# A change to a kernel

A Trainium2 kernel in raw Bass. Each change is traced through the code before it is run; then its result is given, and at the end why.

## The inputs

From the reference program:

~~~python
kernel_name = 'mk_decoder_preln_d1_seqx_r8_495d3c'
~~~

The reference program's inputs, by name, type and shape:

~~~text
x: float32 [4, 256, 256]
ctx_512: float32 [4, 256, 64]
L0_attn_Wqkv: float32 [768, 256]
L0_attn_Wout: float32 [256, 256]
L0_xattn_Wq: float32 [64, 64]
L0_xattn_Wk: float32 [64, 64]
L0_xattn_gamma_raw: float32 []
L0_ffn_gate_w: float32 [256, 64]
L0_ffn_bias: float32 [64]
L0_ffn_w_gate: float32 [64, 256, 96]
L0_ffn_w_up: float32 [64, 256, 96]
L0_ffn_w_down: float32 [64, 96, 256]
L0_ffn_ws_gate: float32 [256, 96]
L0_ffn_ws_up: float32 [256, 96]
L0_ffn_ws_down: float32 [96, 256]
~~~

## The kernel

This version passes the check below. Parts that the changes do not touch are left out, as marked.

~~~python
from contextlib import ExitStack
import numpy as np
import concourse.bass as bass
from concourse import mybir
F32 = mybir.dt.float32
BF16 = mybir.dt.bfloat16
I32 = mybir.dt.int32
ALU = mybir.AluOpType
ACT = mybir.ActivationFunctionType
AX = mybir.AxisListType.X
P = 128
B, S, E = 4, 256, 256
T = B * S
NT = T // P
TPB = S // P
H, D = 16, 16
# ... lines 17 to 19 left out
NE, KE, FF = 64, 6, 96
NG, KG = 8, 4
CAP = 2 * (2 * 128 * KE // NE)
CP = 64
SCALE = 2.5
NP = NE // 2
EPG = 8
PPG = EPG // 2
NSM = NE // EPG
# ... lines 29 to 41 stand in the diff
PIECES = [(t, slice(0, E)) for t in range(NT - 1)] + [(NT - 1, slice(0, E // 2)), (NT - 1, slice(E // 2, E))]
NQ = 4
NS = NP - NQ
WARM_IN, WARM = 10, 30
EPS = 1e-5
NEG = -1e30
TERMS_Q = (0, 0, 0, 1, 1, 2)
TERMS_K = (0, 1, 2, 0, 1, 0)
KT = len(TERMS_Q) * D
HPC = P // D
STEPS = [(step[:-1] if step[0] not in "FGZ" else step[0], int(step[-1] if step[0] not in "FGZ" else step[1:])) for step in """
    A1a0 X00 A1a1 X10 A1b0 A1c0 A2a0 A1d0 A1b1 A2b0 A2c0 A2d0 A1c1 X20 A2a1 A2b1 F2 A1a2 A2c1 F28 MT0 A2d1 U00 U10 A1d1
    F3 U20 A1b2 F1 A1c2 F11 U30 U40 A1a3 A1d2 U50 A2a2 MS0 MT1 F13 A2b2 U01 A2c2 A1b3 A2d2 F12 U11 A1c3 A2a3 U21 F5 U31
    ME0 F3 U41 A2b3 F2 A2c3 U51 MS1 A2d3 F6 ME1 F3 A1d3 MT2 F8 D1b0 R0 D1a0 U02 D1c0 F3 U12 D1d0 F4 U22 D1e0 F6 D1a1 U32
    D20 F2 U42 F3 U52 ME2 MS2 MT3 F8 U03 F6 D1b1 D1c1 G9 D3a0 D3b0 U13 V0 G18 U23 F4 D1d1 D1e1 U33 D1a2 G1 F3 U43 P0 D21
    G3 U53 G6 MS3 G44 ME3 D1b2 F1 G47 MT4 F18 G8 D3a1 G17 F9 G25 F7 G16 F32 D1c2 F8 G2 F36 G9 F24 G7 F38 G13 F34 G2 F12
    Z2 F6 G3 F58 G3 F16 G17 F7 G38 F9 G7 F9 G22 F8 G1 F17 G2 F25 G7 F8 G7 D3b1 F13 G20 F26 U04 G25 U14 G15 F6 G97 F25 G2
    F34 G2 F13 G11 F23 G7 Z5 G1 F15 G8 U24 G9 F4 G3 F40 Z5 F70 G6 R1 F4 G1 F21 G9 F24 G7 D1d2 F39 G3 F49 D1e2 F48 G3 F21
# ... lines 60 to 73 stand in the diff
AREAS = {"gen": [], "proj": [], "unit": [], "out": []}
USES = {"A1b": ("gen", "xnT"), "A1d": ("gen", "v"), "D1a": ("gen", "aT"), "D1d": ("gen", "onT"), "D1e": ("gen", "att"),
        "D3a": ("gen", "x3T"), "D3b": ("gen", "lg"), "X0": ("proj", "QT"), "X1": ("proj", "KT"), "A1c": ("proj", "qk"), "D1b": ("proj", "otok"),
        "P": ("gen", "pos")}
NORMS = []
for _st, _b in STEPS:
# ... lines 80 to 83 left out
        AREAS["unit"] += [("sim", 0), ("sim", 1)]
    if _st == "MT" and _b >= 1:
        AREAS["gen"] += [("mT", _b - 1)]
        AREAS["out"] += [(0, _b - 1), (1, _b - 1)]
    if _st[0] == "U":
        _n = int(_st[1])
# ... lines 90 to 96 stand in the diff
    slot_dram = nc.dram_tensor("slot_rows", [SLOTS, ROW], F32, kind="Internal").ap()
    z_dram = nc.dram_tensor("expert_rows", [T * 8, E], F32, kind="Internal").ap()
    with ExitStack() as ctx:
        def sb(name, shape, dt=F32):
            return ctx.enter_context(nc.sbuf_tensor(name, shape, dt))
        def pb(name, shape):
            return ctx.enter_context(nc.psum_tensor(name, shape, F32))
        def sem(name):
            return ctx.enter_context(nc.semaphore(name))
        res = sb("res", [P, NT, E])
        rows = sb("rows", [P, NT, ROW])
        x3 = rows[:, :, 0:E]
# ... lines 109 to 113 left out
        identf = sb("identf", [P, P])
# ... lines 115 to 121 left out
        slot_token = sb("slot_token", [P, NQ])
        row_tile = sb("row_tile", [P, NQ], I32)
        count = adj[:, 0:T // S, :].rearrange("p t s -> p (t s)")
# ... lines 125 to 138 left out
        ARENA = 31744
        arena = sb("arena", [P, ARENA])
        at = {"attention": 0, "moe": 0}
        def cut(phase, *shape, dt=F32):
            n = int(np.prod(shape))
            words = n if dt != BF16 else (n + 1) // 2
            a = arena[:, at[phase]:at[phase] + words]
            at[phase] += words
            if dt != F32:
                a = a.bitcast(dt)
            names = "abcde"[:len(shape)]
            if len(shape) > 1:
                a = a.rearrange(f"p ({' '.join(names)}) -> p {' '.join(names)}",
                                **{k: v for k, v in zip(names[1:], shape[1:])})
            return a
        AT = "attention"
# ... lines 155 to 179 left out
        otok = cut(AT, TPB, E)
# ... lines 181 to 188 left out
        MO = "moe"
# ... lines 190 to 206 left out
        kept = cut(MO, NT, NE)
        goal = cut(MO, NT, NE)
        rank = cut(MO, NT, NE)
        top8 = cut(MO, NT, 8)
        place = cut(MO, NT, 8, dt=I32)
        assert at[MO] <= 7680
# ... lines 213 to 219 stand in the diff
        ssh = yrow[:, 0:T // E].rearrange("p a b -> p (a b)")
        rowi = cut(MO, NP, dt=I32)
        wslot = cut(MO, NP)
        xgT = cut(MO, 2, 2, 2, P)
        act = cut(MO, 2, 2, FF)
# ... lines 225 to 231 stand in the diff
        proj = pb("proj", [P, 1024])
        gen = pb("gen", [P, 512])
        outp = pb("outp", [P, 512])
        tail_area = [unit[:, 0, 0:512], unit[:, 0, 512:1024], unit[:, 1, 0:512], unit[:, 1, 512:1024],
                     proj[:, 0:512], proj[:, 512:1024], gen, outp]
        genb = gen[:, :].bitcast(BF16)
        x_in = [sem(f"x_in{b}") for b in range(B)]
        ctx_in, gamma_in, rope_in, wqkv_in, wo_in, moe_in = (sem(n) for n in ("ctx_in", "gamma_in", "rope_in", "wqkv_in", "wo_in", "moe_in"))
        stack_in = [sem(f"stack_in{b}") for b in range(B)]
        blank_out = sem("blank_out")
        placed = [sem(f"placed{k}") for k in range(KE)]
# ... lines 243 to 248 stand in the diff
        dve_step, act_step, pool_step = sem("dve_step"), sem("act_step"), sem("pool_step")
        full = {a: sem(f"{a}_full") for a in AREAS}
        free = {"gen": sem("gen_free"), "proj": sem("proj_free"), "out": sem("out_free"),
                "unit": [sem("unit_free0"), sem("unit_free1")]}
        ident_ready, pads_ready, const_ready, order_ready, pick_ready, moe_pads = (
            sem(n) for n in ("ident_ready", "pads_ready", "const_ready", "order_ready", "pick_ready", "moe_pads"))
        zero_ready, ones_ready = sem("zero_ready"), sem("ones_ready")
        gamma_sig, gamma_ready, vaug_ready = sem("gamma_sig"), sem("gamma_ready"), sem("vaug_ready")
        var_ready, norm_ready, spread_ready = sem("var_ready"), sem("norm_ready"), sem("spread_ready")
        xn_ready, shuffled, sin_done, roped, part0, rest_ready, part1, part2 = (
            sem(n) for n in ("xn_ready", "shuffled", "sin_done", "roped", "part0", "rest_ready", "part1", "part2"))
        shift_ready, sim_ready, adj_row = (sem(n) for n in ("shift_ready", "sim_ready", "adj_row"))
        x3_ready = sem("x3_ready")
        sel_ready, place_ready = sem("sel_ready"), sem("place_ready")
        sh_act = sem("sh_act")
        index_ready = sem("index_ready")
        xt_full, xt_free, gu_full, act_ready, hid_ready, ht_full, ht_free, y_full, y_free = (
            sem(n) for n in ("xt_full", "xt_free", "gu_full", "act_ready", "hid_ready", "ht_full", "ht_free",
                             "y_full", "y_free"))
        fin_ready, count_ready, hot_ready, last_full = (
            sem(n) for n in ("fin_ready", "count_ready", "hot_ready", "last_full"))
        rest_added = sem("rest_added")
        def filled(eng, area, name):
            eng.wait_ge(full[area], nth(area, name) + 1)
        def emptied(eng, area, name):
            n = nth(area, name)
            if area == "unit":
                eng.wait_ge(free["unit"][n % 2], n // 2 + 1)
            else:
                eng.wait_ge(free[area], n + 1)
# ... lines 279 to 286 left out
            return ring2[:, s - RA, 0:8 * FF].rearrange("p (e c n) -> p e c n", e=2, c=2)
        def down_weights(p):
            s = p % RP
            return ring_dn[:, s] if s < RA else ring2[:, s - RA, 8 * FF:].rearrange("p (e n) -> p e n", e=2)
        def probs_at(key):
# ... lines 292 to 298 stand in the diff
            xv = x.rearrange("(t p) e -> p t e", p=P)
            sp.dma_start(ctxs[0:DC, :], ctxT).then_inc(ctx_in, 16)
            sp.dma_start(wx[0:DC, :, 0:DC], wxT.rearrange("a k n -> k a n")).then_inc(ctx_in, 16)
            sp.dma_start(res[:, 0:TPB, :], xv[:, 0:TPB, :]).then_inc(x_in[0], 16)
            sp.dma_start(wqkv, wqkvT.rearrange("(c p) n -> p c n", p=P)).then_inc(wqkv_in, 16)
            sp.dma_start(cosb, cosT).then_inc(rope_in, 16)
            sp.dma_start(sinb, sinT).then_inc(rope_in, 16)
            sp.dma_start(gam[:, 0:1], gamma.to_broadcast((P, 1))).then_inc(gamma_in, 16)
            for b in range(1, B):
                sp.dma_start(res[:, TPB * b:TPB * b + TPB, :], xv[:, TPB * b:TPB * b + TPB, :]).then_inc(x_in[b], 16)
            sp.dma_start(wo, woT.rearrange("(c p) n -> p c n", p=P)).then_inc(wo_in, 16)
            sp.dma_start(gatew[:, :, :], gate_w.rearrange("(c p) n -> p c n", p=P)).then_inc(moe_in, 16)
            sp.dma_start(wsgu[:, :, :], ws_gu.rearrange("(c p) n -> p c n", p=P)).then_inc(moe_in, 16)
            sp.dma_start(wsdn[:, :], ws_dn).then_inc(moe_in, 16)
            sp.dma_start(biasb[:, :], bias.to_broadcast((P, NE))).then_inc(moe_in, 16)
            def ring_fill(p):
                sp.dma_start(gate_up_weights(p).rearrange("p e c n -> p (e c n)"), w_gu[p]).then_inc(ring_in[p % RP], 16)
                sp.dma_start(down_weights(p)[0:FF].rearrange("p e n -> p (e n)"), w_dn[p]).then_inc(ring_in[p % RP], 16)
            def stack(b, j):
                sp.wait_ge((part0, part1, part2)[j], b + 1)
                for a, dst, terms in ((0, qst, TERMS_Q), (1, kst, TERMS_K)):
                    src = parts[b % 2][:, j, 2 * a:2 * a + 2, :].rearrange("p c s -> p (c s)")
                    for n, term in enumerate(terms):
# ... lines 322 to 328 stand in the diff
                        filled(sp, "unit", (T_UNITS[-1], b - 3))
                    for j in range(3):
                        stack(b, j)
                    if b == B - 1:
                        sp.wait_ge(zero_ready, 1)
                        sp.dma_start(slot_dram.rearrange("(a p) w -> p a w", p=P), blank[:, :].unsqueeze(1).broadcast_to((P, SLOTS // P, ROW))).then_inc(blank_out, 16)
                        zv = z_dram.rearrange("(t p k) n -> t p k n", p=P, k=8)
                        for t in range(NT):
                            sp.dma_start(zv[t, :, 0:KE, :], zero[:, :].unsqueeze(1).broadcast_to((P, KE, E))).then_inc(z_zeroed, 16)
                if (stage, b) == ("D3a", 1):
                    filled(sp, "unit", (T_UNITS[-1], 2))
                    sp.wait_ge(adj_row, B)
                if (stage, b) == ("D3a", B - 1):
# ... lines 342 to 354 stand in the diff
            ov = out.rearrange("(t p) e -> t p e", p=P)
            def rows_in(i):
                t, cols = PIECES[i]
                sp.dma_start(zin[:, i % NZ, :, cols], zv[t, :, 0:KE, cols]).then_inc(z_in[i % NZ], 16)
            for i in range(NZ):
                rows_in(i)
            for i, (t, cols) in enumerate(PIECES):
                sp.wait_ge(fin_ready, i + 1)
                sp.dma_start(ov[t, :, cols], fin[:, i % NZ, cols]).then_inc(out_done[i % NZ], 16)
                if i + NZ < len(PIECES):
                    rows_in(i + NZ)
            for s in range(NZ):
                sp.wait_ge(out_done[s], 16 * len(range(s, len(PIECES), NZ)))
        @block.tensor
        def _(pe):
            mm = nc.tensor.matmul
            def claim(area, name):
                n = nth(area, name)
                if area == "unit":
                    if n >= 2:
                        pe.wait_ge(free["unit"][n % 2], n // 2)
                elif n >= 1:
                    pe.wait_ge(free[area], n)
            def context_projection(m):
# ... lines 379 to 384 left out
                last.then_inc(full["proj"], 1)
# ... lines 386 to 461 left out
            def units(n):
                def step(b):
                    if n == 0 and b >= 1:
                        emptied(pe, "gen", ("mT", b - 1))
                    if n == 0 and b < B:
                        pe.wait_ge(stack_in[b], 16 * 2 * len(TERMS_Q))
                    if b >= 1:
                        t_unit(b - 1, T_UNITS[n])
                    if b < B:
                        s_unit(b, S_UNITS[n])
                    if b >= 1 and n >= 3:
                        pv(b - 1, n - 3)
                return step
# ... lines 475 to 498 left out
            def project_out(b):
# ... lines 500 to 505 left out
                last.then_inc(full["gen"], 1)
            def transpose_x3(b):
                claim("gen", ("x3T", b))
                pe.wait_ge(x3_ready, b + 1)
# ... lines 510 to 512 left out
                last.then_inc(full["gen"], 1)
            def router(b):
# ... lines 515 to 521 left out
                last.then_inc(full["gen"], 1)
            def shared_in(n):
                claim("unit", ("sg", n))
                emptied(pe, "gen", ("x3T", 2 * n + 1))
                for g in range(2):
                    for c in range(2):
                        last = mm(unit_at(("sg", n))[0:FF, g * 512:(g + 1) * 512], wsgu[:, c, g * FF:(g + 1) * FF], x3T[:, c, n * 512:(n + 1) * 512], start=(c == 0), stop=(c == 1))
                last.then_inc(full["unit"], 1)
            def shared_out(n):
                area, to = (("unit", unit_at(("sd", 0))), ("proj", proj))[n]
                claim(area, ("sd", n))
                emptied(pe, "unit", ("sg", n))
                for j in range(4):
                    t = 4 * n + j
                    last = mm(to[:, j * E:(j + 1) * E], hsh[0:FF, t * P:(t + 1) * P], wsdn[:, :], start=True, stop=True)
                last.then_inc(full[area], 1)
            def positions(n):
                claim("gen", ("pos", n))
                pe.wait_ge(sel_ready, n + 1)
                pe.wait_ge(order_ready, 1)
                pe.wait_ge(pick_ready, 1)
                sf = selb.rearrange("p t e -> p (t e)")
                t0, t1 = GROUPS[n]
                for j in range(t1):
                    last = mm(gen[:, t0 * NE:t1 * NE], ones[:, :] if j else tri[:, :], sf[:, (NT - 1 - j + t0) * NE:(NT - 1 - j + t1) * NE], start=(j == 0), stop=(j == t1 - 1))
                last.then_inc(full["gen"], 1)
# ... lines 548 to 563 stand in the diff
                    pe.wait_ge(moe_pads, 1)
                pe.wait_ge(xt_free, n + 1)
                if n >= 2:
                    pe.wait_ge(hid_ready, n - 1)
                for j, p in enumerate(BUNDLES[n]):
                    pe.wait_ge(ring_in[p % RP], 32 * (p // RP + 1))
                    at = (n % 2) * 512 + j * E
                    for c in range(2):
                        for e in range(2):
                            last = mm(unit[CP * e:CP * e + CP, 1, at:at + 2 * FF], xgT[:, n % 2, j, c, CP * e:CP * (e + 1)],
                                      gate_up_weights(p)[:, e, c], start=(c == 0), stop=(c == 1), tile_position=(0, CP * e))
                last.then_inc(gu_full, 1)
            def hidden(n):
                pe.wait_ge(hid_ready, n + 1)
                if n >= 1:
                    pe.wait_ge(ht_free, n)
                for j, _ in enumerate(BUNDLES[n]):
                    last = nc.tensor.transpose(outp[0:FF, j * P:(j + 1) * P], hid[:, n % 2, j, :], identf[:, :])
                last.then_inc(ht_full, 1)
            def down(n):
                pe.wait_ge(ht_free, n + 1)
                if n >= 2:
                    pe.wait_ge(y_free, BUNDLES[n - 2][-1] + 1)
                for j, p in enumerate(BUNDLES[n]):
                    at = (n % 2) * 512 + j * E
                    for e in range(2):
                        last = mm(proj[CP * e:CP * e + CP, at:at + E], hidT[0:FF, n % 2, j, CP * e:CP * (e + 1)],
                                  down_weights(p)[0:FF, e, :], start=True, stop=True, tile_position=(0, CP * e))
                last.then_inc(y_full, 1)
# ... lines 593 to 599 stand in the diff
                if stage in run:
# ... lines 601 to 622 stand in the diff
            pe.wait_ge(hid_ready, NB)
            pe.wait_ge(ht_free, NB)
            pe.wait_ge(y_free, NP)
            for t in range(NT):
# ... lines 627 to 633 stand in the diff
            steps = [0]
            act_fn = nc.scalar.activation
            def link(ins):
                steps[0] += 1
                ins.then_inc(act_step, 1)
                sc.wait_ge(act_step, steps[0])
            def copy_ctx(name, dst):
                filled(sc, "proj", (name, 0))
                nc.scalar.copy(dst, proj[:, :]).then_inc(free["proj"], 1)
            def similarity():
                sc.wait_ge(gamma_in, 16)
                act_fn(gam[:, 1:2], gam[:, 0:1], ACT.Sigmoid).then_inc(gamma_sig, 1)
# ... lines 646 to 650 left out
            def spread(dst, src, kind, b):
                k = int(kind[2]) - 1
                sc.wait_ge(norm_ready, NORMS.index((kind, b)) + 1)
                for t in range(TPB):
                    ins = act_fn(dst[:, t, :], src[:, t, :], ACT.Identity, bias=shift[:, k, t:t + 1], scale=rstd[:, k, t:t + 1])
# ... lines 656 to 662 left out
            def mixing(b):
# ... lines 664 to 666 left out
                for t in range(TPB):
                    ins = act_fn(mix[:, t, :], adj[:, TPB * b + t, :], ACT.Identity, bias=shift[:, 1, t:t + 1], scale=gam[:, 3:4])
# ... lines 669 to 721 left out
            def scores(b):
# ... lines 723 to 725 left out
                act_fn(score[:, TPB * b:TPB * b + TPB, :], gen[:, 0:TPB * NE].rearrange("p (t e) -> p t e", t=TPB), ACT.Sigmoid).then_inc(free["gen"], 1)
            def shared_silu(n):
                filled(sc, "unit", ("sg", n))
                act_fn(ssh[0:FF, n * 512:(n + 1) * 512], unit_at(("sg", n))[0:FF, 0:512], ACT.Silu).then_inc(sh_act, 1)
            run = {"X0": lambda b: copy_ctx("QT", cq), "X1": lambda b: copy_ctx("KT", ck), "X2": lambda b: similarity(),
                   "A1a": norm1, "D2": mixing, "A1b": norm_dims, "A1d": values, "A2b": first_part, "A2d": second_part, "ME": last_outputs,
                   "D1d": output_dims, "D3a": x3_dims, "D3b": scores, **{f"U{n}": exponentials(n) for n in range(6)}}
            for stage, b in STEPS:
                if stage in run:
# ... lines 735 to 756 stand in the diff
                if 0 <= m - 3 < NB:
                    n = m - 3
                    sc.wait_ge(y_full, n + 1)
                    for j, q in enumerate(BUNDLES[n]):
                        if q >= NY:
                            sc.wait_ge(scattered[q % NY], 16 * (q // NY))
                        sc.wait_ge(index_ready, q // PPG + 1)
                        at = (n % 2) * 512 + j * E
                        act_fn(yrow[:, q % NY, :], proj[:, at:at + E], ACT.Copy, scale=wslot[:, q:q + 1]).then_inc(y_free, 1)
        @block.gpsimd
        def _(gp):
            steps = [0]
            def link(ins):
                steps[0] += 1
                ins.then_inc(pool_step, 1)
# ... lines 772 to 775 left out
            pool.affine_select(out=identf[:, :], in_=identf[:, :], compare_op=ALU.not_equal, fill=1.0,
                               base=0, pattern=[[-1, P]], channel_multiplier=1).then_inc(ident_ready, 1)
            gp.wait_ge(ident_ready, 1)
            def inverse_root(kind, b):
# ... lines 780 to 782 left out
                if b >= 1:
                    gp.wait_ge({"ln1": xn_ready, "ln2": spread_ready, "ln3": x3_ready}[kind], b)
# ... lines 785 to 792 left out
            def constants():
# ... lines 794 to 798 left out
                link(pool.affine_select(out=masks, in_=masks, compare_op=ALU.is_ge, fill=NEG, base=0,
                                        pattern=[[-1, P]], channel_multiplier=1))
                link(pool.memset(masksT, 0.0))
                link(pool.affine_select(out=masksT, in_=masksT, compare_op=ALU.is_ge, fill=NEG, base=0,
                                        pattern=[[1, P]], channel_multiplier=-1))
                link(pool.memset(nmp, 0.0))
                link(pool.memset(sel, 0.0))
                for j in range(3):
                    end = pool.affine_select(out=sel, in_=sel, compare_op=ALU.not_equal, fill=1.0, base=-16 * j,
                                             pattern=[[-1, H], [0, P]], channel_multiplier=1)
# ... lines 809 to 818 left out
            def moe_constants():
                link(pool.memset(tri[:, :], 1.0))
                link(pool.affine_select(out=tri[:, :], in_=tri[:, :], compare_op=ALU.is_ge, fill=0.0, base=-1,
                                        pattern=[[1, P]], channel_multiplier=-1))
# ... lines 823 to 827 left out
            def times_sin(b):
# ... lines 829 to 831 left out
                pool.tensor_tensor(qks, qks, sinb.unsqueeze(1).broadcast_to((P, 4, S)), ALU.mult).then_inc(sin_done, 1)
# ... lines 833 to 845 left out
                if b == 1:
                    gamma_constants()
                if b == 2:
                    moe_constants()
            def routing_constants(_):
# ... lines 851 to 856 stand in the diff
                link(pool.memset(cand[:, :, NE:], 3 * NEG))
                pool.memset(selb[:, 0:NT - 1, :], 0.0).then_inc(pick_ready, 1)
            last_slot = gp.to_reg(SLOTS - 1)
            last_row = gp.to_reg(T * 8 - 1)
            placements = [(t, k) for t in range(NT) for k in range(KE)]
            def place_rows(n):
                if n and len(placements) == NT * KE:
                    gp.wait_ge(blank_out, 16)
                for _ in range(min(n, len(placements))):
                    t, k = placements.pop(0)
                    gp.wait_ge(place_ready, [t0 <= t < t1 for t0, t1 in GROUPS].index(True) + 1)
# ... lines 868 to 870 left out
            run = {"V": routing_constants, "Z": lambda n: place_rows(min(n, len(placements) - TPB * KE)), "A1a": lambda b: inverse_root("ln1", b), "A2a": times_sin, "A2b": rope_sum, "A2c": first_rest, "A2d": third_part,
# ... lines 872 to 878 left out
            gp.wait_ge(x3_ready, B)
# ... lines 880 to 882 left out
            pool.memset(wslot, 0.0).then_inc(moe_pads, 1)
# ... lines 884 to 899 left out
        def _(ve):
            steps = [0]
            v = nc.vector
            def mark(ins):
                steps[0] += 1
                ins.then_inc(dve_step, 1)
                return steps[0]
# ... lines 907 to 910 left out
            def adjacency():
                rounds = (TOPA - 1) // 8
                col = (TOPA - 1) % 8
                for t in range(0, NT, 2):
# ... lines 915 to 928 left out
                    for i in range(2):
                        need(last[i])
                        ins = v.scalar_tensor_tensor(adj[:, t + i, :], simS[:, t + i, :], best[:, i, col:col + 1], adj[:, t + i, :], ALU.is_ge, ALU.mult)
# ... lines 932 to 944 left out
            def stats(kind, b, src):
# ... lines 946 to 953 left out
                for t in range(TPB):
                    need(ends[t])
                    ins = v.bn_aggr(mv[:, k, t, :], st6[:, t, :])
# ... lines 957 to 969 left out
            def rope_products(b):
# ... lines 971 to 975 left out
                ins = v.stream_shuffle(qks.rearrange("p m s -> p (m s)"), proj[:, :], [i ^ HPC for i in range(32)])
# ... lines 977 to 980 left out
                v.tensor_tensor(qkc, pv, cosb.unsqueeze(1).broadcast_to((P, 4, S)), ALU.mult).then_inc(free["proj"], 1)
# ... lines 982 to 1004 left out
            def maxima(i):
                def step(b):
                    if b == B:
                        return
                    key = S_UNITS[i]
                    _, t, u = key
                    n = P * (t + 1)
                    c = 1024 // n
                    filled(ve, "unit", (key, b))
                    v.tensor_reduce(nmax[:, t, c * u:c * u + c], unit_at((key, b)).rearrange("p (h k) -> p h k", k=n), axis=AX,
                                    op=ALU.max, negate=True).then_inc(unit_free((key, b)), 1)
                return step
# ... lines 1017 to 1043 left out
            def mixing(b):
# ... lines 1045 to 1051 left out
            def routing(n):
                t0, t1 = GROUPS[n]
# ... lines 1054 to 1143 left out
                v.tensor_tensor_scan(fl(rank[:, ts]), fl(keep[:, 0:nt, :]), fl(kept[:, ts]), 0.0, ALU.mult, ALU.add).then_inc(free["gen"], 1)
# ... lines 1145 to 1153 left out
                v.tensor_scalar(place[:, ts], top8[:, ts], -1.0, float(FAR), ALU.mult, ALU.add).then_inc(place_ready, 1)
                yield
            routers = [routing(n) for n in range(NG2)]
            router_at = [0]
            def route_next(n):
                router_at[0] = n
# ... lines 1160 to 1165 stand in the diff
                v.tensor_tensor(hsh[0:FF, cols], ssh[0:FF, cols], unit_at(("sg", n))[0:FF, 512:1024], ALU.mult).then_inc(unit_free(("sg", n)), 1)
            def shared_add(n):
                area, of = (("unit", unit_at(("sd", 0))), ("proj", proj[:, :]))[n]
                filled(ve, area, ("sd", n))
# ... lines 1170 to 1182 stand in the diff
            def last_tokens():
                ve.wait_ge(index_ready, NSM)
                ve.wait_ge(count_ready, 1)
# ... lines 1186 to 1196 stand in the diff
                if stage == "G":
                    route_some(b)
                if stage == "D1a":
                    while at_tile[0] < TPB * (b + 1):
                        fill(1)
                if stage in run:
# ... lines 1203 to 1237 stand in the diff
                            slot_meta(p // PPG)
                        if p == NS + 1:
                            last_tokens()
                if NB - 3 <= m < NB - 3 + NQ:
                    one_hot(m - NB + 3)
# ... lines 1243 to 1262 left out
def kernel(x, ctx_512, L0_attn_Wqkv, L0_attn_Wout, L0_xattn_Wq, L0_xattn_Wk, L0_xattn_gamma_raw, L0_ffn_gate_w, L0_ffn_bias,
# ... lines 1264 to 1272 left out
    ins = {
# ... lines 1274 to 1297 left out
~~~

## The check

Each version is built for the chip and then run in the instruction-level simulator with its race detector on. The run must end, and the outputs must be finite and agree with the reference within bounds. A version can fail by a data race, a semaphore race, a deadlock, NaN or inf, wrong values, a read of memory that it has not written, or a refusal by the build. The simulator fills memory that was never written with NaN and refuses most reads of bytes that still belong to an earlier tile.

## Change 1, to the kernel above

~~~diff
--- before.py
+++ after.py
@@ -29,13 +29,15 @@
 GROUPS = ((0, 2), (2, 4), (4, 6), (6, 8))
 NG2 = len(GROUPS)
 RA = 8
-RP = 22
+RP = 19
 ROW = 3 * E // 2
 SLOTS = NE * CAP
 FAR = 16384
 NX = 4
-BUNDLES = [(0,), (1,)] + [(p, p + 1) for p in range(2, NP - 2, 2)] + [(NP - 2,), (NP - 1,)]
+BUNDLES = [(p, p + 1) for p in range(0, NP - 2, 2)] + [(NP - 2,), (NP - 1,)]
 NB = len(BUNDLES)
+HEAD = PPG // 2
+HEAD_COLS = PPG * 2 * CAP
 HOME = [n for n, pairs in enumerate(BUNDLES) for _ in pairs]
 NY = 8
 NZ = 8
@@ -60,14 +62,14 @@
     U34 F18 G2 F77 U44 G3 F87 G4 F27 G2 D22 G6 F1 G24 F17 P1 F20 G1 F44 G14 F26 G2 F16 G4 Z1 F31 G5 F6 G5 F3 G2 F17 G4
     F55 U54 G5 F3 G6 F31 G13 F6 G1 F80 G3 F35 G8 F17 G2 F1 G26 F64 G4 F63 G14 F7 G5 F62 D3a2 G18 F41 ME4 G14 F4 G9 F4
     G17 F5 G12 F21 G62 F4 G8 F18 D1a3 G4 F13 G4 D1b3 F36 G6 F8 G6 F6 G5 F27 Z7 F5 G8 F19 G8 D3b2 F37 G8 F47 G11 F10 G7
-    F23 G15 F2 G5 F36 D1c3 F48 G1 F108 G3 F60 G4 F38 G5 F1 G6 F7 G5 F16 G9 F27 G107 F29 R2 F5 G13 D1d3 Z1 F22 D1e3 F36
-    G4 F27 G9 F7 Z2 F21 D23 G5 F1 Z1 F19 G10 F5 Z4 G4 F10 Z5 F50 G7 F10 G2 Z5 F10 G7 F6 G16 F6 G22 Z4 F25 Z2 F4 Z4 G4 F3
-    Z10 F1 Z9 G3 F20 Z10 F11 G2 Z7 G3 F1 G2 F25 G9 Z4 G13 F26 Z1 G4 F47 G2 Z35 F23 Z3 F3 G3 F41 Z7 G11 F5 G7 F1 Z7 F6 Z1
-    G2 F24 P2 F7 G10 Z6 F8 G5 F11 Z9 F3 G8 F3 Z4 F38 Z4 G13 F5 G17 F8 Z27 G13 F6 G1 Z9 G2 F3 Z2 F14 Z10 G1 F10 Z15 F4
-    Z10 F9 MS4 Z7 G13 F1 G8 F1 Z11 F7 Z8 F15 G2 F18 G3 F4 G2 F19 G11 F4 Z16 F20 Z8 G5 F12 G4 F5 Z9 G5 Z16 F2 Z25 F22 Z3
-    F31 Z16 D3a3 Z3 F10 Z10 G21 F19 Z23 F1 Z2 F30 Z8 G5 Z7 G5 F9 Z9 F130 Z1 G11 D3b3 F6 Z5 G4 F17 Z5 F16 G3 F23 Z6 F5 G7
-    F45 G19 F11 G4 F3 Z10 F3 G4 Z32 F16 G6 F5 G15 Z14 F9 G4 F3 Z9 F45 Z2 F47 Z17 G13 Z6 F1 Z8 F17 Z6 G6 Z7 F20 G113 Z16
-    F20 Z1 F5 Z19 F37 Z9 G13 F23 Z3 G2 F2 R3 G13 F14 G6 Z3 F12 G8 Z20
+    F23 G15 F2 G5 F36 D1c3 F48 G1 F108 G3 F60 G4 F38 G5 F1 G6 F7 G5 F16 G9 F27 G107 F29 R2 F5 G13 D1d3 Z1 F22 D1e3 H0
+    F36 G4 F27 G9 F7 Z2 F21 D23 H1 G5 F1 Z1 F19 G10 F5 Z4 G4 F10 Z5 F50 G7 F10 G2 Z5 F10 G7 F6 G16 F6 G22 Z4 F25 Z2 F4
+    Z4 G4 F3 Z10 F1 Z9 G3 F20 Z10 F11 G2 Z7 G3 F1 G2 F25 G9 Z4 G13 F26 Z1 G4 F47 G2 Z35 F23 Z3 F3 G3 F41 Z7 G11 F5 G7 F1
+    Z7 F6 Z1 G2 F24 P2 F7 G10 Z6 F8 G5 F11 Z9 F3 G8 F3 Z4 F38 Z4 G13 F5 G17 F8 Z27 G13 F6 G1 Z9 G2 F3 Z2 F14 Z10 G1 F10
+    Z15 F4 Z10 F9 MS4 Z7 G13 F1 G8 F1 Z11 F7 Z8 F15 G2 F18 G3 F4 G2 F19 G11 F4 Z16 F20 Z8 G5 F12 G4 F5 Z9 G5 Z16 F2 Z25
+    F22 Z3 F31 Z16 D3a3 Z3 F10 Z10 G21 F19 Z23 F1 Z2 F30 Z8 G5 Z7 G5 F9 Z9 F130 Z1 G11 D3b3 F6 Z5 G4 F17 Z5 F16 G3 F23
+    Z6 F5 G7 F45 G19 F11 G4 F3 Z10 F3 G4 Z32 F16 G6 F5 G15 Z14 F9 G4 F3 Z9 F45 Z2 F47 Z17 G13 Z6 F1 Z8 F17 Z6 G6 Z7 F20
+    G113 Z16 F20 Z1 F5 Z19 F37 Z9 G13 F23 Z3 G2 F2 H2 R3 G13 F14 G6 Z3 F12 G8 Z20
 """.split()]
 S_UNITS = [("S", 0, 0), ("S", 0, 1), ("S", 1, 0), ("S", 1, 1), ("S", 1, 2), ("S", 1, 3)]
 T_UNITS = [("T", 1, 0), ("T", 0, 0), ("T", 0, 1), ("T", 1, 1), ("T", 0, 2), ("T", 0, 3)]
@@ -90,7 +92,7 @@
         AREAS["unit"] += [(T_UNITS[_n], _b - 1)] * (_b >= 1) + [(S_UNITS[_n], _b)] * (_b < B)
 AREAS["unit"] += [("sg", 0), ("sg", 1), ("sd", 0)]
 AREAS["gen"] += [("pos", NG2 - 1)]
-AREAS["proj"] += [("sd", 1)]
+AREAS["proj"] += [("head", 0), ("sd", 1)]
 def nth(area, name):
     return AREAS[area].index(name)
 def decoder_kernel(nc, x, cosT, sinT, ctxT, wxT, wqkvT, woT, gamma, gate_w, bias, w_gu, w_dn, ws_gu, ws_dn, out):
@@ -213,7 +215,11 @@
         xg = arena[:, 0:NX * PPG * ROW].rearrange("p (x q w) -> p x q w", x=NX, q=PPG)
         at[MO] = NX * PPG * ROW + PPG * (ROW + 4)
         base = at[MO]
-        hot = arena[:, 0:NQ * T].rearrange("p (q t) -> p q t", q=NQ)
+        first_meta = at[MO]
+        cut(MO, PPG * (2 * EPG + 4))
+        picks = cut(MO, NT, HEAD_COLS)
+        aims = cut(MO, HEAD_COLS)
+        hot = [arena[:, q * T:(q + 1) * T] for q in range(NQ - 1)] + [arena[:, 3 * PPG * ROW:3 * PPG * ROW + T]]
         ring2 = cut(MO, RP - RA, 2 * 2 * 2 * FF + 2 * E)
         hsh = cut(MO, T)
         yrow = cut(MO, NY, E)
@@ -225,7 +231,7 @@
         hid = cut(MO, 2, 2, FF)
         hidT = cut(MO, 2, 2, P)
         assert at[MO] <= ARENA
-        at[MO] = base + (NP - RP - RA) * (8 * FF + 2 * E)
+        at[MO] = base
         zin = cut(MO, NZ, KE, E)
         fin = cut(MO, NZ, E)
         unit = pb("unit", [P, 2, 1024])
@@ -243,6 +249,7 @@
         z_zeroed = sem("z_zeroed")
         ring_in = [sem(f"ring_in{i}") for i in range(RP)]
         slots_in = [sem(f"slots_in{i}") for i in range(NX)]
+        first_in, aims_ready, picks_ready = sem("first_in"), sem("aims_ready"), sem("picks_ready")
         scattered = [sem(f"scattered{i}") for i in range(NY)]
         z_in = [sem(f"z_in{i}") for i in range(NZ)]
         out_done = [sem(f"out_done{i}") for i in range(NZ)]
@@ -292,7 +299,15 @@
             return prob[:, T_UNITS.index(key), :]
         def slot_half(eng, g, e):
             src = slot_dram[(2 * g + e) * PPG * CAP:(2 * g + e + 1) * PPG * CAP].rearrange("(s q) w -> s (q w)", q=PPG)
-            eng.dma_start(xg[CP * e:CP * e + CAP, g % NX].rearrange("p q w -> p (q w)"), src).then_inc(slots_in[g % NX], 16)
+            x = (g - 1) % NX
+            eng.dma_start(xg[CP * e:CP * e + CAP, x].rearrange("p q w -> p (q w)"), src).then_inc(slots_in[x], 16)
+        def slots_wait(eng, g):
+            eng.wait_ge(slots_in[(g - 1) % NX], 32 * ((g - 1) // NX + 1))
+        def first_rows(eng):
+            for e in range(2):
+                src = slot_dram[e * PPG * CAP:(e + 1) * PPG * CAP, E:E + 2 * EPG].rearrange("(s q) w -> s q w", q=PPG)
+                to = arena[CP * e:CP * e + CAP, first_meta:first_meta + PPG * 2 * EPG].rearrange("p (q w) -> p q w", q=PPG)
+                eng.dma_start(to, src).then_inc(first_in, 16)
         block = ctx.enter_context(nc.Block())
         @block.sync
         def _(sp):
@@ -322,7 +337,7 @@
                         if term == j:
                             to = dst[b % 3][n * D:(n + 1) * D].rearrange("p (g c) s -> p g (c s)", c=2)
                             sp.dma_start(to, src).then_inc(stack_in[b], 16)
-            later = {("A2d", 1): range(0, 1), ("A2d", 2): range(1, RA - 6), ("D3a", 1): range(RA - 6, RA + 5), ("D3a", 3): range(RA + 5, RP)}
+            later = {("A2d", 1): range(0, 1), ("A2d", 2): range(1, RA - 6), ("D3a", 1): range(RA - 6, RA + 2), ("D3a", 3): range(RA + 2, RP)}
             for stage, b in STEPS:
                 if stage == "A2d":
                     if b >= 3:
@@ -342,13 +357,19 @@
                     filled(sp, "gen", ("att", B - 1))
                 for p in later.get((stage, b), ()):
                     ring_fill(p)
+            def refill(p):
+                sp.wait_ge(y_full, HOME[p] + 1)
+                ring_fill(p + RP)
+            for p in range(PPG):
+                refill(p)
             for k in range(KE):
                 sp.wait_ge(placed[k], 16 * NT)
-            for g in range(NX):
+            slot_half(sp, 1, 0)
+            first_rows(sp)
+            for g in range(2, NX + 1):
                 slot_half(sp, g, 0)
-            for p in range(NP - RP):
-                sp.wait_ge(y_full, HOME[p] + 1)
-                ring_fill(p + RP)
+            for p in range(PPG, NP - RP):
+                refill(p)
             for s in range(NY):
                 sp.wait_ge(scattered[s], 16 * len(range(s, NS, NY)))
             zv = z_dram.rearrange("(t p k) n -> t p k n", p=P, k=8)
@@ -548,16 +569,26 @@
             def keep_clock(n, area=proj):
                 for _ in range(n):
                     mm(area[:, 0:384], ones[:, :], ones[:, :].unsqueeze(1).broadcast_to((P, 3, P)), start=True, stop=True)
+            def head_tokens(n):
+                if n == 0:
+                    claim("proj", ("head", 0))
+                pe.wait_ge(x3_ready, n + 1)
+                pe.wait_ge(picks_ready, n + 1)
+                for t in range(TPB * n, TPB * n + TPB):
+                    for c in range(2):
+                        last = mm(proj[:, c * 512:c * 512 + HEAD_COLS], x3[:, t, c * P:(c + 1) * P], picks[:, t, :], start=(t == 0), stop=(t == NT - 1))
+                if n == B - 1:
+                    last.then_inc(full["proj"], 1)
             def tokens_in(n):
                 if n >= 2:
                     pe.wait_ge(xt_free, n - 1)
                 for j, p in enumerate(BUNDLES[n]):
                     g, q = divmod(p, PPG)
                     if q == 0:
-                        pe.wait_ge(slots_in[g % NX], 32 * (g // NX + 1))
+                        slots_wait(pe, g)
                     for c in range(2):
                         at = (n % 2) * 512 + j * E + c * P
-                        last = nc.tensor.transpose(unit[:, 0, at:at + P], xg[:, g % NX, q, c * P:(c + 1) * P], identf[:, :])
+                        last = nc.tensor.transpose(unit[:, 0, at:at + P], xg[:, (g - 1) % NX, q, c * P:(c + 1) * P], identf[:, :])
                 last.then_inc(xt_full, 1)
             def gate_up(n):
                 if n == 0:
@@ -593,7 +624,7 @@
             run = {"X0": lambda b: context_projection(0), "X1": lambda b: context_projection(1), "X2": lambda b: similarity(),
                    "A1b": transpose_norm, "A1c": project_qk, "A1d": project_v, "MT": shifts_turned, "ME": last_outputs,
                    "D1a": adjacency_turned, "D1b": heads_by_token, "D1d": heads_by_dim, "D1e": project_out,
-                   "D3a": transpose_x3, "D3b": router, "P": positions, **{f"U{n}": units(n) for n in range(6)}}
+                   "D3a": transpose_x3, "D3b": router, "P": positions, "H": head_tokens, **{f"U{n}": units(n) for n in range(6)}}
             pe.wait_ge(ones_ready, 1)
             keep_clock(WARM_IN)
             for stage, b in STEPS:
@@ -601,22 +632,30 @@
                     run[stage](b)
             positions(NG2 - 1)
             shared_in(0)
+            head_tokens(B - 1)
             shared_in(1)
+            emptied(pe, "unit", ("sg", 1))
+            for n in range(HEAD):
+                gate_up(n)
             shared_out(0)
             shared_out(1)
-            emptied(pe, "unit", ("sd", 0))
-            emptied(pe, "unit", ("sg", 1))
+            hidden(0)
+            hidden(1)
+            emptied(pe, "proj", ("sd", 1))
+            for n in range(HEAD):
+                down(n)
+            pe.wait_ge(ht_free, HEAD)
             pe.wait_ge(placed[KE - 3], 16 * NT)
             keep_clock(WARM, outp)
-            emptied(pe, "proj", ("sd", 1))
-            for n in range(NB + 3):
+            emptied(pe, "unit", ("sd", 0))
+            for n in range(HEAD, NB + 3):
                 if n < NB:
                     tokens_in(n)
-                if 0 <= n - 1 < NB:
+                if HEAD <= n - 1 < NB:
                     gate_up(n - 1)
-                if 0 <= n - 3 < NB:
+                if HEAD <= n - 3 < NB:
                     down(n - 3)
-                if 0 <= n - 2 < NB:
+                if HEAD <= n - 2 < NB:
                     hidden(n - 2)
             pe.wait_ge(hot_ready, NQ)
             pe.wait_ge(xt_free, NB)
@@ -627,7 +666,7 @@
                 to = tail_area[t][:, 0:E]
                 mm(to, identf[:, :], res[:, t, :], start=True, stop=False)
                 for q in range(NQ):
-                    last = mm(to, hot[:, q, t * P:(t + 1) * P], yrow[:, (NS + q) % NY, :], start=False, stop=(q == NQ - 1))
+                    last = mm(to, hot[q][:, t * P:(t + 1) * P], yrow[:, (NS + q) % NY, :], start=False, stop=(q == NQ - 1))
                 last.then_inc(last_full, 1)
         @block.scalar
         def _(sc):
@@ -735,22 +774,26 @@
                     run[stage](b)
             shared_silu(0)
             shared_silu(1)
+            def gate_silu(n):
+                k = len(BUNDLES[n])
+                sc.wait_ge(gu_full, n + 1)
+                if n >= 2:
+                    sc.wait_ge(hid_ready, n - 1)
+                gates = unit[:, 1, (n % 2) * 512:(n % 2) * 512 + k * E].rearrange("p (j w) -> p j w", j=k)
+                act_fn(act[:, n % 2, 0:k, :], gates[:, :, 0:FF], ACT.Silu).then_inc(act_ready, 1)
+            for n in range(HEAD):
+                gate_silu(n)
             for k in range(KE):
                 sc.wait_ge(placed[k], 16 * NT)
-            for g in range(NX):
+            for g in range(1, NX + 1):
                 slot_half(sc, g, 1)
-            for m in range(NB + 3):
-                if 0 <= m - 1 < NB:
+            for m in range(HEAD + 1, NB + 3):
+                if m - 1 < NB:
                     n = m - 1
-                    k = len(BUNDLES[n])
-                    sc.wait_ge(gu_full, n + 1)
-                    if n >= 2:
-                        sc.wait_ge(hid_ready, n - 1)
-                    gates = unit[:, 1, (n % 2) * 512:(n % 2) * 512 + k * E].rearrange("p (j w) -> p j w", j=k)
-                    act_fn(act[:, n % 2, 0:k, :], gates[:, :, 0:FF], ACT.Silu).then_inc(act_ready, 1)
-                    for g in range(NX, NSM):
+                    gate_silu(n)
+                    for g in range(NX + 1, NSM):
                         if HOME[PPG * (g - NX + 1) - 1] == n:
-                            sc.wait_ge(xt_full, n + 1)
+                            sc.wait_ge(xt_full, n + 1 - HEAD)
                             sc.wait_ge(index_ready, g - NX + 1)
                             slot_half(sc, g, 0)
                             slot_half(sc, g, 1)
@@ -851,6 +894,7 @@
                 filled(gp, "gen", ("v", B - 1))
                 gp.wait_ge(stack_in[B - 1], 16 * 2 * len(TERMS_Q))
                 filled(gp, "unit", (T_UNITS[-1], 1))
+                pool.iota(aims.rearrange("p (q e s) -> p q e s", q=PPG, e=2), pattern=[[-1, PPG], [-PPG * CAP, 2], [-PPG, CAP]], base=FAR, channel_multiplier=0, allow_small_or_imprecise_dtypes=True).then_inc(aims_ready, 1)
                 link(pool.memset(gsum, NEG))
                 link(pool.memset(gpick, NEG))
                 link(pool.memset(epick, 3 * NEG))
@@ -1160,6 +1204,15 @@
             def route_some(n):
                 for _ in range(n):
                     next(routers[router_at[0]], None)
+            def head_picks(n):
+                if n == 0:
+                    ve.wait_ge(aims_ready, 1)
+                t0, t1 = GROUPS[n]
+                ve.wait_ge(place_ready, n + 1)
+                v.tensor_tensor(picks[:, t0:t1, :].rearrange("p t (e s) -> p t e s", s=CAP),
+                                goal[:, t0:t1, 0:EPG].unsqueeze(3).broadcast_to((P, t1 - t0, EPG, CAP)),
+                                aims.rearrange("p (e s) -> p e s", s=CAP).unsqueeze(1).broadcast_to((P, t1 - t0, EPG, CAP)),
+                                ALU.is_equal).then_inc(picks_ready, 1)
             def shared_hidden(n):
                 ve.wait_ge(sh_act, n + 1)
                 cols = slice(n * 512, (n + 1) * 512)
@@ -1170,13 +1223,15 @@
                 r = res[:, 4 * n:4 * n + 4, :].rearrange("p t e -> p (t e)")
                 v.tensor_tensor(r, r, of, ALU.add).then_inc(free["proj"] if n else unit_free(("sd", 0)), 1)
             def slot_meta(g):
-                ve.wait_ge(slots_in[g % NX], 32 * (g // NX + 1))
                 if g == 0:
+                    ve.wait_ge(first_in, 32)
                     ve.wait_ge(moe_pads, 1)
+                else:
+                    slots_wait(ve, g)
                 cols = slice(PPG * g, PPG * (g + 1))
                 for e in range(2):
-                    first = (g % NX) * PPG * ROW + E + 2 * (EPG * g + e)
-                    some = arena[CP * e:CP * e + CAP, first:first + PPG * (ROW + 4)].rearrange("p (q w) -> p q w", q=PPG)
+                    first, run = (first_meta + 2 * e, 2 * EPG + 4) if g == 0 else (((g - 1) % NX) * PPG * ROW + E + 2 * (EPG * g + e), ROW + 4)
+                    some = arena[CP * e:CP * e + CAP, first:first + PPG * run].rearrange("p (q w) -> p q w", q=PPG)
                     v.tensor_copy(wslot[CP * e:CP * e + CAP, cols], some[:, :, 0])
                     ins = v.tensor_copy(rowi[CP * e:CP * e + CAP, cols], some[:, :, 1])
                 ins.then_inc(index_ready, 1)
@@ -1186,11 +1241,11 @@
                 need(mark(v.tensor_scalar(row_tile[:, :], rowi[:, NS:], 3, None, ALU.arith_shift_right)))
                 need(mark(v.tensor_copy(slot_token[:, :], row_tile[:, :])))
             def one_hot(q):
-                v.tensor_scalar(hot[:, q, :], count, slot_token[:, q:q + 1], None, ALU.is_equal).then_inc(hot_ready, 1)
+                v.tensor_scalar(hot[q], count, slot_token[:, q:q + 1], None, ALU.is_equal).then_inc(hot_ready, 1)
             pads()
             run = {"A1a": norm1_stats, "A2a": rope_products, "A2b": rope_sum, "A2c": first_rest, "A2d": third_part,
                    "MT": shifts_turned, "MS": shift_parts, "D1a": add_transposed, "D1c": head_average, "D1e": attention_residual,
-                   "D2": mixing, "R": route_next, **{f"U{n}": maxima(n) for n in range(6)}}
+                   "D2": mixing, "R": route_next, "H": head_picks, **{f"U{n}": maxima(n) for n in range(6)}}
             for stage, b in STEPS:
                 if stage == "F":
                     fill(b)
@@ -1203,35 +1258,60 @@
                     run[stage](b)
             for _ in routers[NG2 - 1]:
                 pass
+            def take_tokens(m):
+                k = len(BUNDLES[m])
+                if m < HEAD:
+                    filled(ve, "proj", ("head", 0))
+                else:
+                    ve.wait_ge(xt_full, m + 1 - HEAD)
+                if m >= 2:
+                    ve.wait_ge(gu_full, m - 1)
+                if m == 0:
+                    ve.wait_ge(moe_pads, 1)
+                if m < HEAD:
+                    for j in range(k):
+                        at = (2 * m + j) * 2 * CAP
+                        ins = v.tensor_copy(xgT[:, m % 2, j].rearrange("p c (e s) -> p c e s", e=2)[:, :, :, 0:CAP],
+                                            proj[:, :].rearrange("p (c w) -> p c w", c=2)[:, :, at:at + 2 * CAP].rearrange("p c (e s) -> p c e s", e=2))
+                        if j < k - 1:
+                            mark(ins)
+                else:
+                    ins = v.tensor_copy(xgT[:, m % 2, 0:k].rearrange("p j c (e s) -> p (j c e) s", e=2)[:, :, 0:CAP],
+                                        unit[:, 0, (m % 2) * 512:(m % 2) * 512 + k * E].rearrange("p (a s) -> p a s", a=4 * k)[:, :, 0:CAP])
+                ins.then_inc(xt_free, 1)
+            def gated(n):
+                k = len(BUNDLES[n])
+                ve.wait_ge(act_ready, n + 1)
+                if n >= 2:
+                    ve.wait_ge(ht_full, n - 1)
+                gates = unit[:, 1, (n % 2) * 512:(n % 2) * 512 + k * E].rearrange("p (j w) -> p j w", j=k)
+                v.tensor_tensor(hid[:, n % 2, 0:k, :], act[:, n % 2, 0:k, :], gates[:, :, FF:2 * FF], ALU.mult).then_inc(hid_ready, 1)
+            def hidden_turned(n):
+                k = len(BUNDLES[n])
+                ve.wait_ge(ht_full, n + 1)
+                if n >= 2:
+                    ve.wait_ge(y_full, n - 1)
+                v.tensor_copy(hidT[0:FF, n % 2, 0:k].rearrange("p j s -> p (j s)"), outp[0:FF, 0:k * P]).then_inc(ht_free, 1)
+            head_picks(B - 1)
             shared_hidden(0)
+            for m in range(HEAD):
+                take_tokens(m)
             shared_hidden(1)
+            for m in range(HEAD):
+                gated(m)
             shared_add(0)
             shared_add(1)
-            for m in range(NB + 3):
+            for m in range(HEAD):
+                hidden_turned(m)
+            for m in range(HEAD, NB + 3):
                 if m < NB:
-                    k = len(BUNDLES[m])
-                    ve.wait_ge(xt_full, m + 1)
-                    if m >= 2:
-                        ve.wait_ge(gu_full, m - 1)
-                    if m == 0:
-                        ve.wait_ge(moe_pads, 1)
-                    v.tensor_copy(xgT[:, m % 2, 0:k].rearrange("p j c (e s) -> p (j c e) s", e=2)[:, :, 0:CAP],
-                                  unit[:, 0, (m % 2) * 512:(m % 2) * 512 + k * E].rearrange("p (a s) -> p a s", a=4 * k)[:, :, 0:CAP]).then_inc(xt_free, 1)
-                if 0 <= m - 1 < NB:
-                    n = m - 1
-                    k = len(BUNDLES[n])
-                    ve.wait_ge(act_ready, n + 1)
-                    if n >= 2:
-                        ve.wait_ge(ht_full, n - 1)
-                    gates = unit[:, 1, (n % 2) * 512:(n % 2) * 512 + k * E].rearrange("p (j w) -> p j w", j=k)
-                    v.tensor_tensor(hid[:, n % 2, 0:k, :], act[:, n % 2, 0:k, :], gates[:, :, FF:2 * FF], ALU.mult).then_inc(hid_ready, 1)
-                if 0 <= m - 2 < NB:
-                    n = m - 2
-                    k = len(BUNDLES[n])
-                    ve.wait_ge(ht_full, n + 1)
-                    if n >= 2:
-                        ve.wait_ge(y_full, n - 1)
-                    v.tensor_copy(hidT[0:FF, n % 2, 0:k].rearrange("p j s -> p (j s)"), outp[0:FF, 0:k * P]).then_inc(ht_free, 1)
+                    take_tokens(m)
+                if HEAD <= m - 1 < NB:
+                    gated(m - 1)
+                if HEAD <= m - 2 < NB:
+                    hidden_turned(m - 2)
+                if m == HEAD:
+                    slot_meta(0)
                 if m < NB:
                     for p in BUNDLES[m]:
                         if p % PPG == 1:
~~~

### Trace

1. Hunks in order.
- Constants: RP 22 to 19; BUNDLES all pairs but the last two; HEAD = 2; HEAD_COLS = 4·2·48 = 384.
- STEPS gains H0, H1, H2. AREAS["proj"] gains ("head", 0) before ("sd", 1).
- Arena: first_meta, picks, aims placed before ring2; hot becomes a list; zin and fin start at `base`.
- Semaphores first_in, aims_ready, picks_ready.
- slot_half uses xg slot (g-1)%NX; slots_wait and first_rows are new.
- SP: the `later` ranges shrink; four refills run before the placed waits; group 0 is fetched as metadata only.
- PE: head_tokens into proj; bundles 0 and 1 run through gate_up, hidden and down around shared_out; the main loop starts at HEAD.
- ACT: gate_silu(0) and gate_silu(1) before the placed waits. Pool: iota of aims.
- DVE: head_picks, slot_meta from first_meta, and take_tokens, gated and hidden_turned as helpers.

2. Bundles. range(0, 30, 2) gives 15 pairs, then (30,) and (31,), so NB = 17. HOME[0..3] = 0,0,1,1. HEAD·2 = 4 pairs = group 0, which matches the 384 picked columns.

3. Space. 6144 + 4·388 = 7696 = base. Metadata runs 7696–7776, picks (8·384) to 10848, aims to 11232, ring2 (11·1280) to 25312, hsh to 26336, yrow to 28384, rowi and wslot to 28448, xgT to 29472, act to 29856, hid to 30240, hidT to 30752. This is under 31744 by 992 words, so the assert holds.

4. Are picks and aims written over live attention data? Before the change SP filled ring2 entries 0..4 (7696–14096) at D3a1, so that range was free by then. Picks are first written at H0, far later. Aims are written at V0 under earlier waits than SP's. The attention cuts at 10848 are left out, so this stays open.

5. Does the head matmul keep its sums? For each t, c = 0 writes bank 0 of proj and c = 1 writes bank 1, with start only at t = 0. The PSUM page of the Trainium skill says a first_mm clears its own bank only, and the two c values are in different banks. No proj user follows D1b3 before the head, since D1b3 is the last proj stage in STEPS and H0 comes after it. H0, H1 and H2 cover tiles 0..5, and head_tokens(3) covers 6 and 7 and raises full["proj"]. The sums hold.

6. Head consumer. take_tokens(0) and (1) do `filled(ve, "proj", ("head", 0))` and copy columns 0..191 and 192..383 of each bank. The last copy of each does only `ins.then_inc(xt_free, 1)`; the j = 0 copy goes through `mark`, which raises dve_step. gate_up(0) needs xt_free 1, gate_up(1) needs 2. Both are met, so PE has real order behind the head's drain.

7. Who raises free["proj"] for the head? Let h be the number of proj entries before it. Entry indices are then 0..h-1, head = h, sd1 = h+1. The counting scheme is printed:
- `claim`: `elif n >= 1: pe.wait_ge(free[area], n)`.
- `emptied`: `eng.wait_ge(free[area], n + 1)`.
Each consumer raises free once: copy_ctx once for QT and once for KT, rope_products once per qk. The otok consumer is left out, but the scheme wants one per entry. So free["proj"] is h when the head is claimed.

8. shared_out(1) then runs `claim(area, ("sd", n))` with area "proj". nth is h+1, so PE waits for free["proj"] >= h+1. The diff shows only one increment candidate, in an unchanged line: `shared_add`, `.then_inc(free["proj"] if n else unit_free(("sd", 0)), 1)`.

9. Could another engine supply it? ACT after STEPS does shared_silu and gate_silu (sh_act, act_ready), then waits on placed. Its proj copies later raise y_free. Pool raises moe_pads and scatter semaphores. SP touches y_full and ring_in. None is free["proj"]. The only escape would be a surplus increment in an unseen line, which would have let earlier claims pass before a drain.

10. Chain after that. PE stops in shared_out(1). DVE finishes gated(0), gated(1) and shared_add(0), then waits in shared_add(1) for full["proj"] = h+2. SP waits in refill(0) for y_full 1, which down(0) would give. Even if the claim passed, `emptied(pe, "proj", ("sd", 1))` wants h+2 while the total is h+1. Both waits are one short.

11. Remaining places: ACT order. DVE slot_meta(0) at m = 2 precedes ACT's first yrow copy at m = 3, which needs index_ready 1. xt_full is consistently shifted by HEAD. The hot pieces at 0..3072 and 4608..5632 avoid xg slot 2, which holds group 7. These agree.

12. Tail reuse. Pairs 27..31 sit in ring slots 8..12, ring2 entries 0..4, words 11232–17632. zin now covers 7696–19984. Before, the offset `(NP - RP - RA)` skipped exactly the two live entries. SP waits only on scattered rows of pairs 0..27, that is through down(13), while down(14..16) and gate_up(16) still read entries 1..4. zin piece 3 (12304–13840) covers pair 28's down weights at 13280–13792. No printed wait orders them, so a data race also stands here, though only at the kernel's end.

13. Weighing. The missing head release stops PE on every schedule at shared_out(1), long before zin is loaded. The zin overlap would be the next failure if the count were somehow met. The aims placement is open but unproven. The forecast is a hang with PE, DVE and SP waiting on each other.

Verdict before the run: it deadlocks (chance of passing: 5 in 100).

### Result

The version deadlocked.

~~~text
DeadlockException: Deadlock detected!
simulate(): machine quiescent with 8 timeline(s) still parked — deadlock:
  Core 0: PE waits for DVE, DVE waits for PE.
  Core 0: PE is stuck at I-1545 (EventSemaphore, just before kernel.py:557): proj_free (Sem180) is 10 and must be >= 11. DVE I-3714 (TensorTensor, kernel.py:1224) would add 1, but DVE is stuck at it.
  Core 0: DVE is stuck at I-3714 (TensorTensor, kernel.py:1224): proj_full (Sem176) is 11 and must be >= 12. PE I-1549 (Matmult, kernel.py:557) would add 1, but comes 4 instructions after I-1545, where PE is stuck.
  Core 0: SP is stuck at I-180 (DMACopy, kernel.py:330): y_full (Sem221) is 0 and must be >= 1. PE I-1562 (Matmult, kernel.py:621) would add 1, but comes 14 instructions after I-1545, where PE is stuck; 16 more instructions would add to it.
  Core 0: ACT is stuck at I-2246 (EventSemaphore, just before kernel.py:783): gu_full (Sem216) is 2 and must be >= 3. PE I-1623 (Matmult, kernel.py:604) would add 1, but comes 67 instructions after I-1545, where PE is stuck; 14 more instructions would add to it.
  Core 0: PL is stuck at I-2743 (DMACopy, kernel.py:931): y_free (Sem222) is 0 and must be >= 1. ACT I-2250 (Activation, kernel.py:808) would add 1, but comes 3 instructions after I-2246, where ACT is stuck; 31 more instructions would add to it.
~~~

## Trying a fix

Steps 7 to 10 found it: `proj_free` (10, needs 11) lacks the head's release, so PE halts in `shared_out(1)` and DVE at `proj_full` 11, needing 12. Step 12's `zin` overlap is mended too: pieces 3 onward wait for `y_full` at `NB`.

~~~diff
--- before.py
+++ after.py
@@ -379,4 +379,6 @@
                 sp.dma_start(zin[:, i % NZ, :, cols], zv[t, :, 0:KE, cols]).then_inc(z_in[i % NZ], 16)
             for i in range(NZ):
+                if i == 3:
+                    sp.wait_ge(y_full, NB)
                 rows_in(i)
             for i, (t, cols) in enumerate(PIECES):
@@ -1275,5 +1277,8 @@
                                             proj[:, :].rearrange("p (c w) -> p c w", c=2)[:, :, at:at + 2 * CAP].rearrange("p c (e s) -> p c e s", e=2))
                         if j < k - 1:
-                            mark(ins)
+                            if m == HEAD - 1:
+                                ins.then_inc(free["proj"], 1)
+                            else:
+                                mark(ins)
                 else:
                     ins = v.tensor_copy(xgT[:, m % 2, 0:k].rearrange("p j c (e s) -> p (j c e) s", e=2)[:, :, 0:CAP],
~~~

The first copy of bundle 1 raises `proj_free` to 11. The second copy is still covered, because `gate_up(1)` waits for `xt_free` 2 before PE reaches `shared_out(1)`. `zin` pieces 0 to 2 end at word 12304, inside ring entry 0, which is dead by then; the rest wait for the last `down`. Neither wait closes a cycle. The placement of `aims` over attention data, and the left-out lines, remain the risk, so passing is only somewhat likelier than not. Chance of passing: 64 in 100.

The patched version passed the check.

The run confirms that the head's missing increment was the deadlock; it passed in the checker, not on a chip. The patch cures it. `proj_free` can rise before the second copy has finished reading, so the order rests on `gate_up(1)`'s `xt_free` wait. No run tested the `zin` wait alone, so it is not proven. It also orders more than it must: piece 7 starts at 18448, past the live words, yet waits too.

## Why change 1 failed

The rule comes from the code: each entry that a later `claim` or `emptied` counts needs one free increment, and that increment must not depend on anything behind the wait that counts it. Before the change each `proj` entry had such a reader. A second rule applies to `zin`: words reused in the arena must be written in an order after their last reader, and the old offset avoided the need by skipping the live entries. A chip would hang too, since these are the program's own waits; the Trainium skill's page on debugging hangs lists unsatisfiable semaphore waits as a cause.

The trace in hindsight. The forecast was right, and by the real cause. Steps 7 and 8 decided it and hold. Step 13 is wrong in one detail: it has PE, DVE and SP waiting on each other, but the message gives a cycle of PE and DVE alone. SP waits for PE from outside it, as do ACT and, through ACT, Pool.

Step 7 rested on the left-out otok consumer; the printed count confirms it. Step 4 left the attention cuts open; the patched version keeps the same layout and passes, which settles it for the checker only.

Step 12's second fault lay behind the deadlock, so no run showed it. Its numbers recount. In the patched version `sp.wait_ge(y_full, NB)` stands before `rows_in(3)`, the first piece that reaches a live word.

To carry over. When a new entry joins a list whose indices set semaphore thresholds, find the instruction that raises the free count for that entry, and check that nothing it waits for lies behind the next claim.
